# A change to a kernel

A Trainium2 kernel in raw Bass. Each change is traced through the code before it is run; then its result is given, and at the end why.

## The inputs

From the reference program:

~~~python
kernel_name = 'mk_gnn_preln_d4_gnn_r8_a6dd3f'
~~~

The reference program's inputs, by name, type and shape:

~~~text
x: float32 [6250, 64]
src: int32 [200000]
dst: int32 [200000]
edge_attr_16: float32 [200000, 16]
edge_attr_32: float32 [200000, 32]
L0_gnn_W_msg: float32 [2, 144, 128]
L0_gnn_b_msg: float32 [2, 128]
L0_gnn_W_ih: float32 [2, 192, 128]
L0_gnn_W_hh: float32 [2, 192, 64]
L0_gnn_b_ih: float32 [2, 192]
L0_gnn_b_hh: float32 [2, 192]
L1_gnn_W1: float32 [64, 128]
L1_gnn_b1: float32 [128]
L1_gnn_W2: float32 [128, 64]
L1_gnn_b2: float32 [64]
L2_gnn_W_l: float32 [64, 64]
L2_gnn_b_l: float32 [64]
L2_gnn_W_r: float32 [64, 64]
L2_gnn_W_e: float32 [16, 64]
L2_gnn_b_e: float32 [64]
L3_gnn_W1: float32 [64, 160]
L3_gnn_b1: float32 [64]
L3_gnn_W2: float32 [64, 64]
L3_gnn_b2: float32 [64]
L3_gnn_w_ih: float32 [192, 64]
L3_gnn_w_hh: float32 [192, 64]
L3_gnn_b_ih: float32 [192]
L3_gnn_b_hh: float32 [192]
~~~

## The kernel

This version passes the check below. Parts that the changes do not touch are left out, as marked.

~~~python
import concourse.bass as bass
from concourse import mybir
from contextlib import ExitStack
P = 128
N = 6250
E = 200000
H = 64
F16, F32 = 16, 32
NT = -(-N // P)
TB = 4
NB = -(-NT // TB)
NTP = NB * TB
CH = -(-E // P)
CHE = CH + 12
CHP = 13 * P
# ... lines 16 to 29 left out
SC = 6
SMAX = -(-(CH + 1) // (2 * SC))
RAW = 2 * 2 * SC
RBG = 4
RBLK = RBG * RAW
RBMAX = -(-SMAX // RBG)
EPS = 1e-5
DW = 8
WT = P // DW
NW = NT * WT
WL = 16
WK = 7
# ... lines 42 to 48 left out
DENSE = 4
# ... lines 50 to 53 left out
HX = H + 2 + E16W
# ... lines 55 to 58 left out
f16 = mybir.dt.float16
# ... lines 60 to 65 left out
AX = mybir.AxisListType.X
ds = bass.ds
def gnn(nc, D, out):
    with ExitStack() as ctx:
        def sb(name, shape, dt=f32):
            return ctx.enter_context(nc.sbuf_tensor(name, shape, dt))
        def ps(name, shape):
            return ctx.enter_context(nc.psum_tensor(name, shape, f32))
        def sem(name):
            return ctx.enter_context(nc.semaphore(name))
# ... lines 76 to 96 left out
        x = sb("x", [P, NTP, H])
        x_flat = x[:, :, :].rearrange("p t f -> p (t f)")
# ... lines 99 to 106 stand in the diff
        dinv = sb("dinv", [P, NTP])
        rcnt = sb("rcnt", [P, NTP])
        has = sb("has", [P, NTP])
        src_i = sb("src_i", [P, CHP], i32)
        dst_s = sb("dst_s", [P, CHP], i16)
        late = sb("late", [P, 2 * CHP])
        lokey = x_flat[:, CHP:2 * CHP]
        dst_i = late[:, CHP:2 * CHP].bitcast(i32)
        key_pairs = late[:, :].bitcast(f16).rearrange("p (c j) -> p c j", j=GW)
        tile_tab = sb("tile_tab", [1, NT + 1, 7], i32)
        win_tab = x_flat[0:1, 0:2 * NW].bitcast(i32).rearrange("o (t a w) -> o t a w", a=2, w=WT)
        flag = sb("flag", [1, 4], i32)
        iota_h = sb("iota_h", [P, WC], f16)
        neg_base = sb("neg_base", [P, NTP])
        pcol_i = sb("pcol_i", [P, 1], i32)
        pcol = sb("pcol", [P, 1])
# ... lines 123 to 127 left out
        zeros = sb("zeros", [P, RBLK])
# ... lines 129 to 131 left out
        W = {k: sb("sb_" + k, list(a.shape)) for k, a in D.items() if k[0] == "w"}
        scr = sb("scr", [P, 3 * CHP])
# ... lines 134 to 148 stand in the diff
        eparts_h = stat_w[:, 0:6 * SC * E16W].bitcast(bf16).rearrange(
            "p (b k j f w) -> p b k j f w", b=2, k=3, j=SC, w=2)[:, :, :, :, :, 1]
        otile = stat_w[:, 6 * SC * E16W:6 * SC * E16W + P * SC].bitcast(bf16).rearrange("p (b d j) -> p b d j", b=2, j=SC)
        visit_tab = stat_w[0:1, 0:VW * 5].bitcast(i32).rearrange("o (b a w) -> o b a w", a=5, w=4)
        group_tab = stat_w[0:1, VW * 5:VW * 5 + GL].bitcast(i32)
        ge_visit = stat_w[:, 0:VW // 2].bitcast(bf16)
        ge_here = stat_w[:, VW // 2:VW].bitcast(bf16)
        vcol = sb("vcol", [P, 4])
        vcol_h = sb("vcol_h", [P, 2], bf16)
        itiles = sb("itiles", [P, P, SC], i16)
        rowp = scr[0:1, 0:2 * P].rearrange("o (p a) -> o p a", a=2)
        rowf = scr[0:1, 2 * P:6 * P].rearrange("o (a p) -> o a p", p=P)
        rowg = scr[0:1, 10 * P:14 * P + 8].rearrange("o (a p) -> o a p", p=P + 2)[:, :, 0:P + 1]
        rowi = scr[0:1, 6 * P:10 * P].bitcast(i32).rearrange("o (a p) -> o a p", p=P)
# ... lines 163 to 176 left out
        lo_end = NT * F16 + 2 * NW + WT * P * GW // 2
        lo_words = [cand_flat[:, 0:P], cand_flat[:, P:2 * P], dif_flat[:, 0:P], dif_flat[:, P:2 * P],
                    scr[:, lo_end:lo_end + P], scr[:, lo_end + P:lo_end + 2 * P]]
        oh_lo = [a.bitcast(bf16).rearrange("p (s j) -> p s j", j=GW) for a in lo_words]
        iota_w = scr[:, NT * F16 + 2 * NW:NT * F16 + 2 * NW + WT * P * GW // 2].bitcast(f16).rearrange(
            "p (w s j) -> p w s j", w=WT, j=GW)
        last_rows = scr[:, 0:NT * F16].rearrange("p (t f) -> p t f", f=F16)
        srch = x_flat[:, 0:CHP].bitcast(i32)
# ... lines 185 to 191 stand in the diff
        rexp = dif_flat[:, RBLK:2 * RBLK]
        rmax = sb("rmax", [P, 2])
        raw0 = x_flat[:, 0:NT * RBLK // 2].bitcast(bf16)
        base = sb("base", [P, NT])
        rall = [arena[:, 8192 + k * NT * RBLK:8192 + (k + 1) * NT * RBLK].rearrange("p (t k) -> p t k", k=RBLK)
# ... lines 197 to 201 left out
        def late_part(width):
            lp[0] += width
            assert lp[0] <= 2 * CHP
            return late[:, lp[0] - width:lp[0]]
# ... lines 206 to 209 left out
        low_b = late_part(CHP // 2).bitcast(bf16)
        low_i = late[:, CHP // 2:CHP // 2 + CHP].bitcast(i32)
        row_g = late[0:1, CHP // 2 + CHP:CHP // 2 + CHP + VW]
        edge_used = [0]
        def edge_part(width):
            edge_used[0] += width
            assert edge_used[0] <= 3 * CHP
            return scr[:, edge_used[0] - width:edge_used[0]]
# ... lines 218 to 241 left out
        hT_odd = late[0:HX, 0:TB * P]
# ... lines 243 to 255 left out
        bank_z = [ps_z[0], ps_z[1], ps_t, ps_a]
        bank_w = [ps_z[0], ps_z[1], ps_t, ps_a]
# ... lines 258 to 282 stand in the diff
        s_win = sem("s_win")
        s_winf = [sem(f"s_winf{i}") for i in range(GF)]
# ... lines 285 to 312 left out
        s_ohf = [sem(f"s_ohf{b}") for b in range(2)]
        s_rawc = sem("s_rawc")
# ... lines 315 to 321 stand in the diff
        s_lgd = sem("s_lgd")
        s_hrdy = sem("s_hrdy")
# ... lines 324 to 372 left out
        def bc(ap2, n):
            return ap2.unsqueeze(2).broadcast_to([ap2.shape[0], ap2.shape[1], n])
# ... lines 375 to 377 left out
        def visits(eng, block, first, last):
            lim = [(1, NG), (0, PAD_C), (0, NT - 1), (0, NT - 1), (0, PAD_C)]
            _, vals = nc.values_load_multi_w_load_instructions(
                visit_tab[0:1, ds(block, 1), first:last, :].rearrange("o b a w -> o (b a w)"), engines=[eng.engine],
# ... lines 382 to 385 left out
        def all_visits(eng, first, last, visit):
            for n, regs in enumerate(visits(eng, 0, first, last)):
                visit(n, n, *regs)
            with eng.Fori(1, NV // 4 - 1) as i:
                for m, regs in enumerate(visits(eng, i, first, last)):
                    visit(None, m, *regs)
            for n0 in (NV // 4 * 4 - 4, NV // 4 * 4):
                for m, regs in enumerate(visits(eng, n0 // 4, first, last)):
                    if n0 + m < NV:
                        visit(n0 + m, m, *regs)
        def load_windows(eng, t, first):
            _, vals = nc.values_load_multi_w_load_instructions(
                win_tab[0:1, ds(t, 1), first:2, :].rearrange("o t a w -> o (t a w)"), engines=[eng.engine],
                min_val=0, max_val=CH, skip_runtime_bounds_check_because="chunk numbers and counts")
            lim = [(0, CH - 1), (0, GWMAX - 1)][first:]
            vals = [nc.s_assert_within(r, *lim[k // WT], skip_runtime_bounds_check_because="the search bounds it")
                    for k, r in enumerate(vals)]
            return [(k % GF, GF + k % 2, k, *vals[k::WT]) for k in range(WT)]
        def load_range(eng, t, which=(0, 1)):
            lim = [(0, CH - 1), (1, GMAX), (0, NT * GMAX), (1, SMAX), (1, RBMAX), (1, RBG), (0, CH - 1)]
            k0, k1 = which[0], which[-1] + 1
            _, vals = nc.values_load_multi_w_load_instructions(
                tile_tab[0:1, ds(t, 1), k0:k1].rearrange("o w a -> o (w a)"), engines=[eng.engine],
                min_val=0, max_val=NT * GMAX, skip_runtime_bounds_check_because="chunk numbers and counts")
# ... lines 410 to 451 stand in the diff
                sp.dma_start(a_dram[ds(t, 1), :, :].rearrange("o p c -> p (o c)"), amat_w[b]).then_inc(s_ast[b], 16)
            def stored(b):
# ... lines 454 to 463 left out
            sp.dma_start(low_i, D["dst_lin"].rearrange("(p k) -> p k", p=P)).then_inc(s_dl, 16)
            sp.dma_start(x[:, :, :], D["x_nm"].rearrange("p (t f) -> p t f", f=H)).then_inc(s_x, 16)
# ... lines 466 to 521 left out
            sp.wait_ge(s_out, 1)
            sp.sem_inc(s_out, -1)
            sp.dma_start(out, x[:, :, :].rearrange("p t f -> p (t f)")).then_inc(s_load, 16)
# ... lines 525 to 536 stand in the diff
            pool.affine_select(out=ident[:, :], in_=ident[:, :], compare_op=ALU.not_equal, fill=1.0,
                               base=0, pattern=[[-1, P]], channel_multiplier=1)
            pool.memset(ident_h[:, :], 0.0).then_inc(s_pool, 1)
            pool.wait_ge(s_pool, 1)
            pool.sem_inc(s_pool, -1)
            pool.affine_select(out=ident_h[:, :], in_=ident_h[:, :], compare_op=ALU.not_equal, fill=1.0,
                               base=0, pattern=[[-1, P]], channel_multiplier=1)
            pool.memset(zeros[:, :], 0.0)
# ... lines 545 to 551 stand in the diff
            with pool.Fori(0, NT) as t:
                lo, _, _, ng = load_range(pool, t, (0, 1, 2, 3))
                with pool.Fori(0, ng) as g:
                    c = first_chunk(pool, lo, g, 2 * SC, CH - 1)
                    for b in range(2):
                        features = e16a[:, ds(c + b * SC, SC), :]
                        pool.wait_ge(s_e3f, 1)
                        pool.sem_inc(s_e3f, -1)
                        pool.tensor_tensor(eparts[:, b, 1, :, :], features, upper(features), ALU.subtract).then_inc(s_pool, 1)
                        pool.wait_ge(s_pool, 1)
                        pool.sem_inc(s_pool, -1)
                        pool.tensor_tensor(eparts[:, b, 2, :, :], eparts[:, b, 1, :, :], eparts_h[:, b, 1, :, :],
                                           ALU.subtract).then_inc(s_e3, 1)
            pool.wait_ge(s_last, 1)
            pool.sem_inc(s_last, -1)
            for t in range(NT):
                pool.indirect_dma_start(last_rows[:, t, :], None, D["e16"],
# ... lines 569 to 571 left out
            def spread():
                pool.wait_ge(s_twd, 1)
                pool.sem_inc(s_twd, -1)
                with pool.Fori(0, NT) as t:
                    lo, ng = load_range(pool, t)
                    with pool.Fori(0, ng) as g:
                        c = first_chunk(pool, lo, g)
                        for b in range(TH):
                            pool.wait_ge(s_gf[b], 1)
                            pool.sem_inc(s_gf[b], -1)
                            pool.tensor_copy(idx_st[:, 2 * b:2 * b + 2], src_i[:, ds(c + 2 * b, 2)]).then_inc(s_idx, 1)
# ... lines 583 to 622 left out
            for g in range(NG):
                pool.wait_ge(s_free, 1)
                pool.sem_inc(s_free, -1)
                for j in range(GC):
                    pool.indirect_dma_start(
                        grow[:, g % RING, j, :], None, ptable,
                        bass.IndirectOffsetOnAxis(ap=src_i[:, g * GC + j:g * GC + j + 1], axis=0)).then_inc(s_row[g % RING], 16)
        @block.scalar
        def _(act):
# ... lines 632 to 685 left out
            act.wait_ge(s_tab, 1)
            act.sem_inc(s_tab, -1)
            act.wait_ge(s_e16, 16)
            with act.Fori(0, NT) as t:
                lo, _, _, ng, nr, n0 = load_range(act, t, (0, 1, 2, 3, 4, 5))
                def columns(g, to, at):
                    c = first_chunk(act, lo, g, 2 * SC, CH - 1)
                    for b in range(2):
                        act.wait_ge(s_e1f, 1)
                        act.sem_inc(s_e1f, -1)
                        act.copy(eparts[:, b, 0, :, :], e16a[:, ds(c + b * SC, SC), :]).then_inc(s_e1, 1)
# ... lines 697 to 710 left out
            for k in range(3):
# ... lines 712 to 714 left out
                act.copy(W[f"w_h{k}"][:, :], bank_c[k][0:HX, 0:256]).then_inc(s_wcd, 1)
# ... lines 716 to 789 left out
            def edge_rows(c, m):
                act.dma_start(dst_rows[:, m, :], low_dram[ds(c * P, GC * P)].partition_broadcast(P)).then_inc(s_db[m], 16)
# ... lines 792 to 804 left out
        def _(pe):
# ... lines 806 to 829 left out
            def edge_net():
                def new(t, m):
# ... lines 832 to 839 left out
                    for j in range(GC):
                        for p in range(3):
                            last = pe.matmul(z[:, j * H:(j + 1) * H], onehotT[:, m, j * P:(j + 1) * P],
                                             qsp[:, ds(t, 1), p * H:(p + 1) * H], start=False, stop=j == GC - 1 and p == 2)
                    last.then_inc(s_z, 1)
                def seg(m):
                    pe.wait_ge(s_rl, 1)
                    pe.sem_inc(s_rl, -1)
                    for j in range(GC):
                        last = pe.matmul(ps_d[:, m % 2, 0:3 * H], masks[:, m, :, j], msg_h[:, m, j, :, :],
                                         start=j == 0, stop=j == GC - 1)
                    last.then_inc(s_sg, 1)
# ... lines 852 to 859 left out
            def front(u, hh):
                pe.wait_ge(s_stg, 1)
                pe.sem_inc(s_stg, -1)
                if u:
                    for j in range(TB):
                        last = pe.transpose(ps_t[:, j * P:(j + 1) * P], stage[:, j, :], ident[:, :])
                if hh:
                    for j in range(TB):
                        last = pe.transpose(ps_m[0:HX, j * P:(j + 1) * P], hstage[:, j, :], ident[:, :])
                last.then_inc(s_tp, 1)
# ... lines 870 to 874 left out
            def gate_products(k, odd=False):
                g, u, hh = (ps_g_odd, uT_odd, hT_odd) if odd else (ps_g, uT, hT)
                for j in range(TB):
                    col = slice(j * P, (j + 1) * P)
                    pe.matmul(g[:, j, :], hh[:, col], W[f"w_h{k}"][:, :], start=True, stop=False)
                    last = pe.matmul(g[:, j, 0:3 * H], u[:, col], W[f"w_i{k}"][:, :], start=False, stop=True)
                last.then_inc(s_gt, 1)
# ... lines 882 to 898 left out
            def tile(k, b):
# ... lines 900 to 903 left out
                for i in range(NT):
                    last = pe.matmul(ps_z[b % 2][:, 0:3 * H], amat[b][:, i, :], hsp[k % 2][:, i, :],
                                     start=(i == 0), stop=(i == NT - 1))
                last.then_inc(s_d, 1)
# ... lines 908 to 912 left out
            def late_rows():
                pe.wait_ge(s_hst, 1)
                pe.sem_inc(s_hst, -1)
                for j in range(TB):
                    last = pe.transpose(ps_m[0:HX, j * P:(j + 1) * P], hstage[:, j, :], ident[:, :])
                last.then_inc(s_tp, 1)
            def late_products():
# ... lines 920 to 923 left out
                for j in range(TB):
                    last = pe.matmul(ps_pq[:, j, :], hT[0:H + 2, j * P:(j + 1) * P], W["w_pq"][:, :], start=True, stop=True)
                last.then_inc(s_pq, 1)
            def layer(k, first=None, second=None, hh=None, pq=False):
# ... lines 928 to 933 left out
                def gates():
# ... lines 935 to 941 left out
                    if hh is None:
                        for j in range(TB):
                            last = second(j, slice(j * P, (j + 1) * P))
                        last.then_inc(s_gt, 1)
# ... lines 946 to 987 left out
            def build_tile(t, dense=False):
                if True:
                    for i, rest, _, more in load_windows(pe, t, 1):
                        pe.wait_ge(s_winf[i], 1)
                        pe.sem_inc(s_winf[i], -1)
                        def group(u):
                            pe.wait_ge(s_wsem, 1)
                            pe.sem_inc(s_wsem, -1)
                            for j in range(GW):
                                m = pe.matmul(bank_w[i][:, 0:WC], oh_lo[u][:, :, j], oh_hi[:, u, j, :],
# ... lines 998 to 1000 left out
                        with pe.If(more):
                            with pe.Fori(0, more):
                                for u in (GF, GF + 1) if dense else (rest,):
# ... lines 1004 to 1009 stand in the diff
            pe.sem_inc(s_tab, -1)
            pe.wait_ge(s_vt, 1)
# ... lines 1012 to 1016 left out
            def stats_tile(t, i):
# ... lines 1018 to 1022 left out
                with pe.Fori(0, ng):
                    for b in range(2):
# ... lines 1025 to 1028 left out
                        for j in range(SC):
# ... lines 1030 to 1035 left out
                        for j in range(SC):
                            m = pe.matmul(sums, otile[:, b, :, j], eparts_h[:, b, :, j, :], start=False, stop=False)
                        m.then_inc(s_ohf[b], 1)
                pe.matmul(sums, zrow_h[0:1, 0:P], zrow_h[0:1, 0:3 * E16W], start=False, stop=True).then_inc(s_st, 1)
            with pe.Fori(0, NT // 2) as i:
# ... lines 1041 to 1046 stand in the diff
                pe.matmul(bank_c[k][:, 256:256 + 3 * H], W[f"w_a{k}"][:, :], W[f"w_i{k}"][:, :], start=True,
                          stop=True).then_inc(s_wc, 1)
            pe.wait_ge(s_wcd, 3)
# ... lines 1050 to 1052 left out
            with pe.Fori(0, DENSE) as t:
                build_tile(t, True)
            with pe.Fori(DENSE, NT) as t:
# ... lines 1056 to 1058 left out
            for b in range(NB):
# ... lines 1060 to 1062 left out
                for j in range(TB):
                    last = pe.transpose((ps_m, ps_acc)[b % 2][0:H, j * P:(j + 1) * P], aux[:, b * TB + j, :], ident[:, :])
                last.then_inc(s_tp, 1)
# ... lines 1066 to 1070 left out
            pe.matmul(ps_d[0:1, 0, 0:VW], vcol_h[:, 0:1], ge_visit, start=True, stop=True)
            pe.matmul(ps_d[0:1, 1, 0:VW], vcol_h[:, 1:2], ge_visit, start=True, stop=True)
            pe.matmul(ps_m[0:1, 0:GL], vcol_h[:, 1:2], ge_here[:, 0:GL], start=True, stop=True).then_inc(s_rows, 1)
# ... lines 1074 to 1078 left out
            pe.matmul(ps_m[0:1, 0:1], ones_c[:, :], lohi[:, 7:8], start=True, stop=True).then_inc(s_flag1, 1)
# ... lines 1080 to 1103 left out
        def _(v):
            def link(ins):
                ins.then_inc(s_v, 1)
                v.wait_ge(s_v, 1)
                v.sem_inc(s_v, -1)
            def block_of(buf, b):
                return buf[:, ds(b * TB, TB), :]
            def norm():
                link(v.reduce_sum(mu[:, :], x[:, :, :], AX))
                link(v.tensor_scalar(mu[:, :], mu[:, :], 1.0 / H, None, ALU.mult))
                v.tensor_tensor(pair[:, :, H:], x[:, :, :], bc(mu[:, :], H), ALU.subtract).then_inc(s_sq, 1)
# ... lines 1115 to 1161 left out
            def edge_net():
# ... lines 1163 to 1167 left out
                def turned(m):
                    v.wait_ge(s_db[m], 16)
                    v.sem_inc(s_db[m], -16)
                    v.tensor_scalar(onehotT[:, m, :], dst_rows[:, m, :], pcol[:, 0:1], None, ALU.is_equal).then_inc(s_ohT, 1)
# ... lines 1172 to 1179 left out
                def visit(n, m, g1, c2, t2, before):
# ... lines 1181 to 1198 left out
                    v.tensor_tensor(msg[:, m, :, 1, :], msg[:, m, :, 0, :], msg_h[:, m, :, 0, :], ALU.subtract).then_inc(s_v, 1)
# ... lines 1200 to 1206 left out
                    v.tensor_tensor(msg[:, m, :, 2, :], msg[:, m, :, 1, :], msg_h[:, m, :, 1, :], ALU.subtract).then_inc(s_rl, 1)
# ... lines 1208 to 1350 left out
            def split(parts, rows, rest, scale=1.0):
                v.sem_inc(s_sp1, 1)
                for t0, t1 in SPLIT:
                    v.wait_ge(s_sp2, 1)
                    v.sem_inc(s_sp2, -1)
                    v.scalar_tensor_tensor(out=rest[:, t0:t1, :], in0=rows[:, t0:t1, :], scalar=scale,
                                           in1=parts[:, t0:t1, 0:H], op0=ALU.mult, op1=ALU.subtract).then_inc(s_sp1, 1)
                for t0, t1 in SPLIT:
                    v.wait_ge(s_sp2, 1)
                    v.sem_inc(s_sp2, -1)
                    v.tensor_tensor(rest[:, t0:t1, :], rest[:, t0:t1, :], parts[:, t0:t1, H:2 * H],
                                    ALU.subtract).then_inc(s_sp1, 1)
# ... lines 1363 to 1389 left out
            def first_sums():
# ... lines 1391 to 1393 left out
                def tile(t, b):
# ... lines 1395 to 1399 left out
                    link(v.tensor_reduce(pair[:, ds(t, 1), 0:H],
                                         ps_z[b % 2][:, 0:3 * H].rearrange("p (k f) -> p f k", k=3), AX, ALU.add))
# ... lines 1402 to 1406 left out
            def build_tile(t, b, dense=False):
                v.wait_ge(s_keys, 1)
                v.sem_inc(s_keys, -1)
                for i, rest, k, lo, more in load_windows(v, t, 0):
                    def group(c, u):
                        v.wait_ge(s_woh[u], 1)
                        v.sem_inc(s_woh[u], -1)
                        v.tensor_tensor(oh_lo[u], iota_w[:, k, :, :],
                                        key_pairs[:, ds(c + b * CHP, 1), :].broadcast_to([P, P, GW]), ALU.is_equal)
# ... lines 1416 to 1420 left out
                    with v.If(more):
                        with v.Fori(0, more) as g:
                            if dense:
                                for a in range(2):
                                    group(first_chunk(v, lo + (GW + a * GW), g, 2 * GW, CHB - GW), GF + a)
# ... lines 1426 to 1433 stand in the diff
            v.tensor_scalar(cidx0[:, :], cidx[:, 0:RBMAX], float(P * 2 * SC * RBG), float(-P * 2 * SC * RBG),
# ... lines 1435 to 1445 stand in the diff
            link(v.tensor_scalar(lohi[:, 5:6], pcol[:, :], float(P // 2 - 1), None, ALU.add))
            link(v.tensor_copy(pw_i[:, 3:4], lohi[:, 5:6]))
            link(v.tensor_scalar(pw_i[:, 1:2], pw_i[:, 3:4], 23, None, ALU.logical_shift_left))
# ... lines 1449 to 1481 stand in the diff
            link(v.tensor_scalar(rowf[:, 3, :], rowf[:, 3, :], float(-(-(1 << 16) // (2 * SC))), None, ALU.mult))
            link(v.tensor_copy(rowi[:, 2, :], rowf[:, 3, :]))
            link(v.tensor_scalar(rowi[:, 0, :], rowi[:, 2, :], 16, None, ALU.arith_shift_right))
            link(v.tensor_copy(rowf[:, 0, :], rowi[:, 0, :]))
            link(v.tensor_scalar(rowf[:, 2, :], rowf[:, 2, :], float(GC - 1), None, ALU.add))
# ... lines 1487 to 1490 left out
            link(v.tensor_scalar(rowf[:, 3, :], rowf[:, 0, :], float(RBG - 1), None, ALU.add))
            link(v.tensor_copy(rowi[:, 2, :], rowf[:, 3, :]))
            link(v.tensor_scalar(rowi[:, 3, :], rowi[:, 2, :], 2, None, ALU.arith_shift_right))
# ... lines 1494 to 1510 stand in the diff
                link(v.tensor_scalar(rowi[:, 3, :], rowi[:, 2, :], 14, None, ALU.arith_shift_right))
                link(v.tensor_copy(to, rowi[:, 3, :]))
            here, last, ahead = rowg[:, 1, 0:P], rowg[:, 3, 1:], rowg[:, 3, 0:P]
            sixths(here, rowp[:, :, 0])
            link(v.tensor_scalar(rowf[:, 3, :], rowp[:, :, 1], 1.0, -1.0, ALU.max, ALU.add))
            v.memset(rowg[:, 3, 0:1], -1.0)
            v.memset(rowf[:, 1, :], 1.0)
            sixths(last, rowf[:, 3, :])
            link(v.tensor_tensor(last, last, here, ALU.max))
            v.tensor_tensor(rowg[:, 2, 0:P], ahead, here, ALU.subtract)
            link(v.tensor_tensor(rowf[:, 2, :], last, here, ALU.subtract))
            link(v.tensor_tensor_scan(rowf[:, 3, :], rowf[:, 2, :], rowf[:, 1, :], 0.0, ALU.add, ALU.add))
            link(v.scalar_tensor_tensor(out=rowg[:, 0, 0:P], in0=rowf[:, 3, :], scalar=-1.0, in1=rowf[:, 2, :],
                                        op0=ALU.add, op1=ALU.subtract))
            link(v.tensor_scalar(rowg[:, 2, 0:NT], rowg[:, 2, 0:NT], 1.0, None, ALU.add))
# ... lines 1526 to 1532 stand in the diff
                v.sem_inc(s_st, -1)
                v.tensor_reduce(aux[:, ds(t, 1), 0:E16W], ps_d[:, i, 0:3 * E16W].rearrange("p (k f) -> p f k", k=3),
                                AX, ALU.add).then_inc(s_stf[i], 1)
                v.tensor_copy(base[:, ds(t, 1)], cidx[:, ds(lo, 1)])
                with v.If(v.snap(nr - 1)):
# ... lines 1538 to 1540 left out
                    with v.Fori(1, nr) as r:
                        link(v.tensor_scalar(rkey_i, raw[:, ds(r * RBLK, RBLK)].bitcast(i32), 23, None,
                                             ALU.logical_shift_right))
                        link(v.tensor_copy(rexp, rkey_i))
                        link(v.scalar_tensor_tensor(out=rsel, in0=rexp, scalar=cidx0[:, ds(r, 1)], in1=rkey,
                                                    op0=ALU.add, op1=ALU.add))
                        link(v.scalar_tensor_tensor(out=rsel, in0=rexp, scalar=1.0,
                                                    in1=rsel, op0=ALU.is_ge, op1=ALU.mult))
                        link(v.reduce_max(rmax[:, 1:2], rsel, AX))
                        link(v.tensor_tensor(rmax[:, 0:1], rmax[:, 0:1], rmax[:, 1:2], ALU.max))
                    link(v.tensor_scalar(last_f[:, ds(t, 1)], rmax[:, 0:1], cidx[:, ds(lo, 1)], None, ALU.add))
            def stats_tile(t, before_it):
                lo, _, _, ng, nr = load_range(v, t, (0, 1, 2, 3, 4))
                link(v.tensor_scalar(itiles[:, :, :], itiles[:, :, :], float(P), None, ALU.add))
                def group(g):
                    c = first_chunk(v, lo, g, 2 * SC, CH - 1)
                    for b in range(2):
# ... lines 1558 to 1561 left out
                        v.tensor_tensor(otile[:, b, :, :], dst_s[:, ds(c + b * SC, SC)].unsqueeze(1).broadcast_to([P, P, SC]),
                                        itiles[:, :, :], ALU.is_equal).then_inc(s_oh, 1)
                group(0)
                before_it()
                with v.If(v.snap(nr - 1)):
                    with v.Fori(1, nr) as r:
                        link(v.tensor_copy(raw[:, ds(r * RBLK, RBLK)], zeros[:, :]))
# ... lines 1569 to 1576 left out
            with v.Fori(0, NT // 2) as i:
                stats_tile(i * 2 + 1, lambda: stats_end(i * 2, 0))
                stats_tile(i * 2 + 2, lambda: stats_end(i * 2 + 1, 1))
# ... lines 1580 to 1586 stand in the diff
            v.tensor_scalar(ge_visit, iota_h[:, 0:VW], vcol[:, 0:1], None, ALU.is_ge)
            v.tensor_scalar(ge_here, iota_h[:, 0:VW], vcol[:, 1:2], None, ALU.is_ge).then_inc(s_ge, 1)
            link(v.tensor_copy(rall[0], raw0.rearrange("p (t k) -> p t k", k=RBLK)))
            link(v.tensor_scalar(rall[1].bitcast(i32), rall[0].bitcast(i32), 23, None, ALU.logical_shift_right))
            link(v.tensor_copy(rall[0], rall[1].bitcast(i32)))
            link(v.tensor_tensor(rall[1], rall[0], rkey.unsqueeze(1).broadcast_to([P, NT, RBLK]), ALU.add))
            link(v.scalar_tensor_tensor(out=rall[1], in0=rall[0], scalar=1.0, in1=rall[1], op0=ALU.is_ge, op1=ALU.mult))
            link(v.reduce_max(rstd[:, 0:NT], rall[1], AX))
# ... lines 1595 to 1601 stand in the diff
            v.wait_ge(s_sqd, 1)
            v.sem_inc(s_sqd, -1)
# ... lines 1604 to 1608 left out
            link(v.tensor_scalar(last_f[:, :], last_f[:, :], 0.0, float(E - 1), ALU.max, ALU.min))
            link(v.tensor_copy(last_i[:, :], last_f[:, :]))
            v.sem_inc(s_last, 1)
            v.tensor_scalar(dsub, dst_i, 3, 26, ALU.bitwise_and, ALU.logical_shift_left)
            link(v.tensor_scalar(dsel, dst_i[:, 0:CHB], 2, 1, ALU.logical_shift_right, ALU.bitwise_and))
            link(v.tensor_scalar(dsub, dsub, ONES_F, None, ALU.bitwise_or))
            link(v.tensor_tensor(dst_word[:, :, 1], dsub_f[:, 0:CHB], dsel, ALU.mult))
            v.tensor_scalar(srch, src_i[:, :], P - 1, None, ALU.bitwise_and)
            link(v.tensor_tensor(dst_word[:, :, 0], dsub_f[:, 0:CHB], dst_word[:, :, 1], ALU.subtract))
            link(v.tensor_scalar(dsub, dst_i, 3, None, ALU.logical_shift_right))
            link(v.tensor_scalar(lokey, dsub, float(P), None, ALU.mult))
            link(v.tensor_tensor(lokey, lokey, srch, ALU.add))
            link(v.tensor_scalar(srch, src_i[:, :], 7, None, ALU.logical_shift_right))
            for w in range(WT):
                v.tensor_scalar(iota_w[:, w, :, :], bc(iota_h[:, 0:P], GW), float(w * P), None, ALU.add)
# ... lines 1624 to 1635 stand in the diff
            with v.Fori(0, DENSE // 2) as i:
                build_tile(i * 2, 0, True)
                build_tile(i * 2 + 1, 1, True)
            with v.Fori(DENSE // 2, NT // 2) as i:
# ... lines 1640 to 1644 left out
            link(v.tensor_tensor(aux[:, 0:NT, 32:32 + F16], last_rows, bc(has[:, 0:NT], F16), ALU.mult))
            link(v.tensor_copy(aux[:, :, 48:49], has[:, :].unsqueeze(2)))
            v.memset(aux[:, :, 49:50], 1.0).then_inc(s_stg, 1)
# ... lines 1648 to 1654 left out
            link(v.reduce_max(lohi[:, 6:7], ored, AX))
            v.tensor_scalar(lohi[:, 7:8], lohi[:, 6:7], 1.0, None, ALU.min).then_inc(s_or, 1)
# ... lines 1657 to 1719 left out
def kernel(**inputs):
# ... lines 1721 to 1723 left out
    I = {k: np.asarray(a) for k, a in inputs.items()}
    def edges(a, pad):
# ... lines 1726 to 1770 left out
    D = {k: nc.dram_tensor("in_" + k, a.shape, mybir.dt.from_np(a.dtype), kind="ExternalInput").ap()
# ... lines 1772 to 1777 left out
~~~

## The check

Each version is built for the chip and then run in the instruction-level simulator with its race detector on. The run must end, and the outputs must be finite and agree with the reference within bounds. A version can fail by a data race, a semaphore race, a deadlock, NaN or inf, wrong values, a read of memory that it has not written, or a refusal by the build. The simulator fills memory that was never written with NaN and refuses most reads of bytes that still belong to an earlier tile.

## Change 1, to the kernel above

~~~diff
--- before.py
+++ after.py
@@ -99,8 +99,6 @@
         h = sb("h", [P, NTP, H])
         aux = h
         h_flat = h[:, :, :].rearrange("p t f -> p (t f)")
-        cmin = h_flat[:, 0:CHP]
-        cmax = h_flat[:, CHP:2 * CHP]
         deg = sb("deg", [P, NTP])
         mu = sb("mu", [P, NTP])
         rstd = sb("rstd", [P, NTP])
@@ -134,15 +132,11 @@
         hsp = [a.bitcast(bf16).rearrange("p (t f) -> p t f", f=3 * H) for a in (scr[:, 0:NT * 3 * H // 2], hsp_odd)]
         raw = scr[:, 0:2 * CHP]
         cidx_i = scr[:, 0:CHP].bitcast(i32)
-        cpick = scr[:, CHP:2 * CHP]
-        cidx_f = scr[:, 0:CHP]
         cidx = scr[:, 2 * CHP:3 * CHP]
         mm13 = sb("mm13", [P, 2, 13])
         mu4 = sb("mu4", [P, TB])
         rstd4 = sb("rstd4", [P, TB])
         lohi = sb("lohi", [P, 8])
-        wlohi = sb("wlohi", [P, WK, 2])
-        wedge = sb("wedge", [P, 2, WK])
         onehot = sb("onehot", [P, GC, P], bf16)
         stat_w = sb("stat_w", [P, VW * 5 + GL])
         eparts = stat_w[:, 0:6 * SC * E16W].rearrange("p (b k j f) -> p b k j f", b=2, k=3, j=SC)
@@ -185,7 +179,11 @@
         dsub = lokey.bitcast(i32)
         dsub_f = lokey
         dsel = dst_word[:, :, 0].bitcast(i32)
-        roww = scr[0:1, NT * F16:NT * F16 + 2 * NW]
+        bound_words = [a[:, k * (NW // 2):(k + 1) * (NW // 2)] for a, n in ((scr, 8), (stat_w, 4), (late, 4)) for k in range(n)]
+        bounds = [a.bitcast(bf16) for a in bound_words]
+        edges = x_flat[:, NT * RBLK // 2:NT * RBLK // 2 + NW // 2].bitcast(f16)
+        first_row = late[0:1, 0:NW]
+        end_row = late[0:1, NW:2 * NW]
         rkey_i = cand_flat[:, 0:RBLK].bitcast(i32)
         rkey = cand_flat[:, RBLK:2 * RBLK]
         rsel = dif_flat[:, 0:RBLK]
@@ -258,25 +256,18 @@
         bank_c = [ps_t, ps_a, ps_m]
         table = nc.dram_tensor("table", (NT * P, 3 * H), bf16).ap()
         ptable = nc.dram_tensor("ptable", (NT * P, H), f32).ap()
-        wlohi_dram = nc.dram_tensor("wlohi_dram", (P * WK, 2), f32).ap()
         a_dram = nc.dram_tensor("a_dram", (NT, P, TC // 4), f32).ap()
-        mm_dram = nc.dram_tensor("mm_dram", (2, CHP), f32).ap()
         low_dram = nc.dram_tensor("low_dram", (CHP * P,), bf16).ap()
-        lohi_dram = nc.dram_tensor("lohi_dram", (P, 2), f32).ap()
         s_x = sem("s_x")
         s_load = sem("s_load")
         s_cst = sem("s_cst")
         s_cst2 = sem("s_cst2")
         s_mm = sem("s_mm")
-        s_mmd = sem("s_mmd")
-        s_mmb = sem("s_mmb")
-        s_lh = sem("s_lh")
-        s_lhd = sem("s_lhd")
-        s_lhr = sem("s_lhr")
+        s_dst = sem("s_dst")
+        s_zero = sem("s_zero")
+        s_bnd = sem("s_bnd")
+        s_bndf = sem("s_bndf")
         s_tab = sem("s_tab")
-        s_wl = sem("s_wl")
-        s_wld = sem("s_wld")
-        s_wlr = sem("s_wlr")
         s_wsem = sem("s_wsem")
         s_keys = sem("s_keys")
         s_woh = [sem(f"s_woh{i}") for i in range(GS)]
@@ -315,7 +306,6 @@
         s_rawz = sem("s_rawz")
         s_raw0 = sem("s_raw0")
         s_st = sem("s_st")
-        s_st2 = sem("s_st2")
         s_stf = [sem("s_stf0"), sem("s_stf1")]
         s_last = sem("s_last")
         s_lg = sem("s_lg")
@@ -410,42 +400,24 @@
             return [nc.s_assert_within(vals[k - k0], *lim[k], skip_runtime_bounds_check_because="the search bounds it")
                     for k in which]
         consts = [k for k in D if k[0] == "w"]
-        n_load = 3 + len(consts)
+        n_load = 2 + len(consts)
         dst_cm = arena[:, 0:13 * P].bitcast(i32)
         consts = [k for k in D if k[0] == "w"]
-        n_load = 3 + len(consts)
+        n_load = 2 + len(consts)
         SPLIT = [(0, 13), (13, 26), (26, 39), (39, NT)]
         PT_B = 8
         PT_SPLIT = [(0, PT_B * TB), (PT_B * TB, NT)]
         block = ctx.enter_context(nc.Block())
         @block.sync
         def _(sp):
+            sp.dma_start(dst_cm, D["dst_lin"].rearrange("(p k) -> p k", p=P)).then_inc(s_dst, 16)
+            sp.dma_start(dst_i[:, :], D["dstT"]).then_inc(s_load, 16)
             sp.dma_start(src_i[:, :], D["srcT"]).then_inc(s_load, 16)
-            sp.dma_start(dst_i[:, :], D["dstT"]).then_inc(s_load, 16)
-            sp.dma_start(dst_cm, D["dst_lin"].rearrange("(p k) -> p k", p=P)).then_inc(s_load, 16)
-            for k in consts:
-                sp.dma_start(W[k][:, :], D[k]).then_inc(s_load, 16)
             sp.wait_ge(s_mm, 1)
             sp.sem_inc(s_mm, -1)
             sp.dma_start(arena[:, :], D["e16p"]).then_inc(s_e16, 16)
-            sp.dma_start(mm_dram.rearrange("a (p k) -> p a k", p=P), mm13[:, :, :]).then_inc(s_mmd, 16)
-            sp.wait_ge(s_mmd, 16)
-            sp.dma_start(cmin, mm_dram[0, :].partition_broadcast(P)).then_inc(s_mmb, 16)
-            sp.dma_start(cmax, mm_dram[1, :].partition_broadcast(P)).then_inc(s_mmb, 16)
-            sp.wait_ge(s_lh, 1)
-            sp.sem_inc(s_lh, -1)
-            sp.dma_start(lohi_dram, lohi[:, 0:2]).then_inc(s_lhd, 16)
-            sp.wait_ge(s_lhd, 16)
-            sp.dma_start(rowp[:, :, :], lohi_dram.rearrange("(o p) a -> o p a", o=1)).then_inc(s_lhr, 16)
-            sp.wait_ge(s_tab, 1)
-            sp.sem_inc(s_tab, -1)
-            sp.wait_ge(s_wl, 1)
-            sp.sem_inc(s_wl, -1)
-            sp.dma_start(wlohi_dram.rearrange("(p k) a -> p k a", k=WK), wlohi[:, :, :]).then_inc(s_wld, 16)
-            sp.wait_ge(s_wld, 16)
-            sp.wait_ge(s_st2, 1)
-            sp.sem_inc(s_st2, -1)
-            sp.dma_start(roww, wlohi_dram[0:NW, :].rearrange("(o w) a -> o (w a)", o=1)).then_inc(s_wlr, 16)
+            for k in consts:
+                sp.dma_start(W[k][:, :], D[k]).then_inc(s_load, 16)
             def store(t, b):
                 sp.wait_ge(s_at[b], 1)
                 sp.sem_inc(s_at[b], -1)
@@ -525,12 +497,14 @@
             sp.wait_ge(s_load, 16 * (n_load + 1))
         @block.gpsimd
         def _(pool):
+            pool.iota(pcol_i[:, :], [[0, 1]], base=0, channel_multiplier=1)
+            pool.iota(cidx_i, [[1, CHP]], base=1, channel_multiplier=0)
+            pool.iota(rkey_i.rearrange("p (k o) -> p k o", o=2), [[P, RBLK // 2], [0, 2]], base=1,
+                      channel_multiplier=0).then_inc(s_cst, 1)
+            pool.memset(vcol_h[:, 0:1], 1.0)
             for s in (s_gtf, s_rzf, *s_rawf, *s_ohf, *s_stf, s_accf, s_df, *s_gf, *s_seg, *s_woh, *s_winf, *s_atf, *s_alf, s_qf):
                 pool.sem_inc(s, 1)
             pool.sem_inc(s_df, 1)
-            pool.iota(pcol_i[:, :], [[0, 1]], base=0, channel_multiplier=1)
-            pool.iota(cidx_i, [[1, CHP]], base=1, channel_multiplier=0)
-            pool.iota(rkey_i.rearrange("p (k o) -> p k o", o=2), [[P, RBLK // 2], [0, 2]], base=1, channel_multiplier=0)
             pool.memset(ident[:, :], 0.0).then_inc(s_pool, 1)
             pool.wait_ge(s_pool, 1)
             pool.sem_inc(s_pool, -1)
@@ -545,7 +519,8 @@
             pool.memset(zrow_h[:, :], 0.0)
             pool.memset(ones_c[:, :], 1.0)
             pool.memset(flag[:, :], 0)
-            pool.memset(lohi[:, :], 0.0).then_inc(s_cst, 1)
+            pool.memset(aux[:, :, :], 0.0)
+            pool.memset(raw0, 0.0).then_inc(s_zero, 1)
             pool.wait_ge(s_tab, 1)
             pool.sem_inc(s_tab, -1)
             pool.wait_ge(s_e16, 16)
@@ -1004,6 +979,15 @@
                                     group(u)
                         pe.matmul(bank_w[i][:, 0:1], zrow_h[0:1, 0:P], zrow_h[:, 0:1], start=False,
                                   stop=True).then_inc(s_win, 1)
+            pe.wait_ge(s_cst, 1)
+            for k in range(13):
+                pe.wait_ge(s_bnd, k + 1)
+                for a in range(2):
+                    for half in range(2):
+                        m = pe.matmul(bank_w[2 * a + half][0:1, 0:NW // 2], vcol_h[:, 0:1],
+                                      bounds[k % 8 * 2 + a][:, half * (NW // 2):(half + 1) * (NW // 2)],
+                                      start=k == 0, stop=k == 12)
+                m.then_inc(s_bndf, 1)
             pe.wait_ge(s_cst2, 1)
             pe.sem_inc(s_cst2, -1)
             pe.wait_ge(s_tab, 1)
@@ -1041,6 +1025,7 @@
                 stats_tile(i * 2, 0)
                 stats_tile(i * 2 + 1, 1)
             stats_tile(NT - 1, 0)
+            pe.wait_ge(s_load, 16 * n_load)
             for k in range(3):
                 pe.matmul(bank_c[k][0:HX, 0:256], ident[0:HX, 0:HX], W[f"w_h{k}"][:, :], start=True, stop=False)
                 pe.matmul(bank_c[k][0:HX, 0:3 * H], W[f"w_x{k}"][:, :], W[f"w_i{k}"][:, :], start=False, stop=True)
@@ -1426,8 +1411,18 @@
                             else:
                                 group(first_chunk(v, lo + GW, g, GW, CHB - GW), rest)
             v.wait_ge(s_cst, 1)
-            v.wait_ge(s_load, 16 * n_load)
             link(v.tensor_copy(cidx, cidx_i))
+            v.tensor_scalar(edges, cidx[:, 0:NW], float(DW), float(-DW), ALU.mult, ALU.add)
+            v.wait_ge(s_dst, 16)
+            v.tensor_reduce(mm13[:, 0, :], dst_cm.rearrange("p (k e) -> p k e", e=P), AX, ALU.min)
+            link(v.tensor_reduce(mm13[:, 1, :], dst_cm.rearrange("p (k e) -> p k e", e=P), AX, ALU.max))
+            v.sem_inc(s_mm, 1)
+            link(v.tensor_scalar(mm13[:, 0, :], mm13[:, 0, :], float(1 - DW), None, ALU.add))
+            for k in range(13):
+                if k >= 8:
+                    v.wait_ge(s_bndf, k - 7)
+                v.tensor_scalar(bounds[k % 8 * 2], edges, mm13[:, 1, k:k + 1], None, ALU.is_gt)
+                v.tensor_scalar(bounds[k % 8 * 2 + 1], edges, mm13[:, 0, k:k + 1], None, ALU.is_ge).then_inc(s_bnd, 1)
             v.tensor_scalar(iota_h[:, :], cidx[:, 0:WC], -1.0, None, ALU.add)
             v.tensor_scalar(tbase[:, :], cidx[:, 0:NTP], float(P), float(-P), ALU.mult, ALU.add)
             v.tensor_scalar(neg_base[:, :], cidx[:, 0:NTP], float(-WT * P), float(WT * P), ALU.mult, ALU.add)
@@ -1435,11 +1430,9 @@
                             ALU.mult, ALU.add)
             v.tensor_copy(pcol[:, :], pcol_i[:, :])
             v.tensor_copy(rkey, rkey_i)
-            v.tensor_copy(itiles[:, :, :], bc(cidx[:, 0:P], SC))
-            link(v.tensor_copy(dst_s[:, :], dst_i))
-            link(v.tensor_scalar(itiles[:, :, :], itiles[:, :, :], float(-(P + 1)), None, ALU.add))
-            v.tensor_reduce(mm13[:, 0, :], dst_cm.rearrange("p (k e) -> p k e", e=P), AX, ALU.min)
-            v.tensor_reduce(mm13[:, 1, :], dst_cm.rearrange("p (k e) -> p k e", e=P), AX, ALU.max).then_inc(s_mm, 1)
+            link(v.tensor_copy(itiles[:, :, :], bc(cidx[:, 0:P], SC)))
+            v.tensor_scalar(itiles[:, :, :], itiles[:, :, :], float(-(P + 1)), None, ALU.add)
+            v.tensor_scalar(cidx, cidx, float(P), float(-P), ALU.mult, ALU.add)
             link(v.tensor_copy(pw_i[:, 0:1], pcol_i[:, :]))
             link(v.tensor_scalar(pw_i[:, 2:3], pcol_i[:, :], 1, None, ALU.bitwise_and))
             link(v.tensor_copy(lohi[:, 4:5], pw_i[:, 2:3]))
@@ -1449,33 +1442,16 @@
             link(v.tensor_tensor(pwf[:, 1:2], pw_i[:, 1:2].bitcast(f32), lohi[:, 4:5], ALU.mult))
             link(v.tensor_tensor(pwf[:, 0:1], pw_i[:, 1:2].bitcast(f32), pwf[:, 1:2], ALU.subtract))
             v.tensor_copy(pw[:, :], pwf[:, :]).then_inc(s_cst2, 1)
-            link(v.tensor_scalar(lohi[:, 2:3], pcol[:, :], float(P), None, ALU.mult))
-            link(v.tensor_scalar(lohi[:, 3:4], lohi[:, 2:3], float(P - 1), None, ALU.add))
-            for k in range(WK):
-                last = v.tensor_scalar(wedge[:, 0, k:k + 1], pcol[:, :], float(WK * DW), float(k * DW), ALU.mult, ALU.add)
-            link(last)
-            link(v.tensor_scalar(wedge[:, 1, :], wedge[:, 0, :], float(DW - 1), None, ALU.add))
-            v.wait_ge(s_mmb, 32)
-            for k in range(WK):
-                link(v.scalar_tensor_tensor(out=cpick, in0=cmin, scalar=wedge[:, 1, k:k + 1], in1=cidx,
-                                            op0=ALU.is_le, op1=ALU.mult))
-                link(v.reduce_max(wlohi[:, k, 1:2], cpick, AX))
-            link(v.scalar_tensor_tensor(out=cpick, in0=cmin, scalar=lohi[:, 3:4], in1=cidx,
-                                        op0=ALU.is_le, op1=ALU.mult))
-            link(v.reduce_max(lohi[:, 1:2], cpick, AX))
-            link(v.tensor_scalar(cidx, cidx, -1.0, float(CHP + 1), ALU.mult, ALU.add))
-            for k in range(WK):
-                link(v.scalar_tensor_tensor(out=cpick, in0=cmax, scalar=wedge[:, 0, k:k + 1], in1=cidx,
-                                            op0=ALU.is_ge, op1=ALU.mult))
-                link(v.reduce_max(wlohi[:, k, 0:1], cpick, AX))
-            link(v.tensor_scalar(wlohi[:, :, 0], wlohi[:, :, 0], -1.0, float(CHP), ALU.mult, ALU.add))
-            v.tensor_scalar(wlohi[:, :, 0], wlohi[:, :, 0], float(CH - 1), None, ALU.min).then_inc(s_wl, 1)
-            link(v.scalar_tensor_tensor(out=cpick, in0=cmax, scalar=lohi[:, 2:3], in1=cidx,
-                                        op0=ALU.is_ge, op1=ALU.mult))
-            link(v.reduce_max(lohi[:, 0:1], cpick, AX))
-            link(v.tensor_scalar(lohi[:, 0:1], lohi[:, 0:1], -1.0, float(CHP), ALU.mult, ALU.add))
-            v.tensor_scalar(lohi[:, 0:1], lohi[:, 0:1], float(CH - 1), None, ALU.min).then_inc(s_lh, 1)
-            v.wait_ge(s_lhr, 16)
+            v.wait_ge(s_load, 32)
+            v.tensor_copy(dst_s[:, :], dst_i)
+            v.wait_ge(s_bndf, 13)
+            for half in range(2):
+                cols = slice(half * (NW // 2), (half + 1) * (NW // 2))
+                v.tensor_scalar(first_row[:, cols], bank_w[half][0:1, 0:NW // 2], float(CH - 1), None, ALU.min)
+                v.tensor_copy(end_row[:, cols], bank_w[2 + half][0:1, 0:NW // 2])
+            link(v.memset(rowp[:, :, :], 0.0))
+            v.tensor_copy(rowp[:, 0:NT, 0], first_row.rearrange("o (t w) -> o t w", w=WT)[:, :, 0])
+            link(v.tensor_copy(rowp[:, 0:NT, 1], end_row.rearrange("o (t w) -> o t w", w=WT)[:, :, WT - 1]))
             link(v.tensor_tensor(rowf[:, 2, :], rowp[:, :, 1], rowp[:, :, 0], ALU.subtract))
             link(v.tensor_scalar(rowf[:, 2, :], rowf[:, 2, :], 1.0, None, ALU.max))
             link(v.tensor_scalar(rowf[:, 3, :], rowf[:, 2, :], float(2 * SC - 1), None, ALU.add))
@@ -1494,17 +1470,16 @@
             link(v.memset(rowf[:, 1, :], 0.0))
             link(v.tensor_tensor_scan(rowf[:, 3, :], rowf[:, 2, :], rowf[:, 1, :], 0.0, ALU.add, ALU.add))
             link(v.memset(tile_tab[:, :, :], 0))
-            v.memset(raw0, 0.0)
             v.memset(last_f[:, :], 0.0)
             v.tensor_scalar(tile_tab[:, 0:NT, 5], rowf[:, 0, 0:NT], float(RBG), None, ALU.min)
             v.tensor_copy(tile_tab[:, 0:NT, 3], rowi[:, 0, 0:NT])
-            link(v.tensor_scalar(cidx, cidx, float(-P), float(P * CHP), ALU.mult, ALU.add))
             v.tensor_copy(tile_tab[:, 0:NT, 0], rowp[:, 0:NT, 0])
             v.tensor_copy(tile_tab[:, 0:NT, 1], rowi[:, 1, 0:NT])
             v.tensor_copy(tile_tab[:, 1:NT + 1, 2], rowf[:, 3, 0:NT])
             v.tensor_copy(tile_tab[:, 0:NT - 1, 6], rowp[:, 1:NT, 0])
             link(v.tensor_copy(tile_tab[:, 0:NT, 4], rowi[:, 3, 0:NT]))
-            v.sem_inc(s_tab, 4)
+            v.wait_ge(s_zero, 1)
+            v.sem_inc(s_tab, 3)
             def sixths(to, of):
                 link(v.tensor_scalar(rowf[:, 2, :], of, float(-(-(1 << 14) // GC)), None, ALU.mult))
                 link(v.tensor_copy(rowi[:, 2, :], rowf[:, 2, :]))
@@ -1526,7 +1501,9 @@
             v.memset(rowg[:, 2, NT:P], 0.0)
             link(v.memset(rowg[:, 0, NT:P], FAR))
             v.sem_inc(s_vt, 1)
-            link(v.memset(aux[:, :, :], 0.0))
+            link(v.tensor_tensor(end_row, end_row, first_row, ALU.subtract))
+            link(v.tensor_scalar(end_row, end_row, 1.0, -1.0, ALU.max, ALU.add))
+            link(v.tensor_scalar(end_row[:, 0:DENSE * WT], end_row[:, 0:DENSE * WT], 2.0, None, ALU.add))
             def stats_end(t, i):
                 lo, _, _, _, nr = load_range(v, t, (0, 1, 2, 3, 4))
                 v.wait_ge(s_st, 1)
@@ -1580,7 +1557,6 @@
             stats_end(NT - 1, 0)
             v.wait_ge(s_raw0, 1)
             v.sem_inc(s_raw0, -1)
-            v.memset(vcol_h[:, 0:1], 1.0)
             v.tensor_scalar(itiles[:, :, :], itiles[:, :, :], float(-P * (NT - 1)), None, ALU.add)
             link(v.tensor_copy(vcol[:, 0:3], ps_acc[:, 0:3]))
             v.tensor_copy(vcol_h[:, 1:2], vcol[:, 2:3])
@@ -1595,7 +1571,6 @@
             link(v.tensor_tensor(rstd[:, 0:NT], rstd[:, 0:NT], base[:, :], ALU.add))
             link(v.tensor_tensor(last_f[:, 0:NT], last_f[:, 0:NT], rstd[:, 0:NT], ALU.max))
             link(v.tensor_scalar(last_f[:, :], last_f[:, :], float(-(P // 2)), None, ALU.add))
-            v.sem_inc(s_st2, 1)
             link(v.tensor_copy(deg[:, :], aux[:, :, F16]))
             link(v.tensor_scalar(dinv[:, :], deg[:, :], 1.0, None, ALU.add))
             v.reciprocal(dinv[:, :], dinv[:, :]).then_inc(s_sq, 1)
@@ -1624,12 +1599,8 @@
             for a in range(0, CHB, CHB // 4):
                 link(v.tensor_tensor(src_hot[:, a:a + CHB // 4, :], bc(srch[:, a:a + CHB // 4], NT),
                                      iota_h[:, 0:NT].unsqueeze(1).broadcast_to([P, CHB // 4, NT]), ALU.is_equal))
-            v.wait_ge(s_wlr, 16)
-            rw = roww.rearrange("o (w a) -> o w a", a=2)
-            link(v.tensor_tensor(rw[:, :, 1], rw[:, :, 1], rw[:, :, 0], ALU.subtract))
-            link(v.tensor_scalar(rw[:, :, 1], rw[:, :, 1], 1.0, -1.0, ALU.max, ALU.add))
-            link(v.tensor_scalar(rw[:, 0:DENSE * WT, 1], rw[:, 0:DENSE * WT, 1], 2.0, None, ALU.add))
-            link(v.tensor_copy(win_tab.rearrange("o t a w -> o t w a"), rw.rearrange("o (t w) a -> o t w a", w=WT)))
+            v.tensor_copy(win_tab[:, :, 0, :], first_row.rearrange("o (t w) -> o t w", w=WT))
+            link(v.tensor_copy(win_tab[:, :, 1, :], end_row.rearrange("o (t w) -> o t w", w=WT)))
             v.tensor_scalar(win_tab[:, 0:DENSE, 1, :], win_tab[:, 0:DENSE, 1, :], 2, None, ALU.arith_shift_right)
             link(v.tensor_scalar(win_tab[:, DENSE:, 1, :], win_tab[:, DENSE:, 1, :], 1, None, ALU.arith_shift_right))
             v.sem_inc(s_build, 2)
~~~

### Trace

1. The hunks, in order.
- Declarations: `cmin`, `cmax`, `cpick`, `cidx_f`, `wlohi`, `wedge`, `roww`, three DRAM scratch tensors and ten semaphores go.
- New views: `bounds` (16 views of 392 words: 8 in `scr`, 4 in `stat_w`, 4 in `late`), `edges` in `x_flat`, `first_row` and `end_row` in `late[0:1]`.
- New semaphores `s_dst`, `s_zero`, `s_bnd`, `s_bndf`; `n_load` drops by one.
- SP: `dst_cm` on `s_dst`; `dst_i` and `src_i` on `s_load`; the `W` loads move behind the `s_mm` wait; the DRAM round trips go.
- Pool: the iotas come first and raise `s_cst`; `vcol_h[:, 0:1]` is set next; `aux` and `raw0` memsets raise `s_zero`; the `lohi` memset goes.
- PE: 13 rounds of 4 matmuls into `bank_w`; a later wait on `s_load`.
- Vector: builds `edges`, `mm13`, `bounds`; reads the banks into `first_row` and `end_row`; fills `rowp` and `win_tab`; `s_tab` gets 3.

2. Numbers. NT = 49, WT = 16, NW = 784, NW//2 = 392, CH = 1563, CHP = 1664, RBLK = 96.
- `scr` bounds 0 to 7: words 0 to 3136.
- `late` bounds 12 to 15: words 0 to 1568.
- `cidx_i` is `scr` words 0 to 1664, `cidx` words 3328 to 4992, `dst_i` is `late` words 1664 to 3328.
- `edges` is `x_flat` words 2352 to 2744; `raw0` is words 0 to 2352.
- `first_row` and `end_row` cover `late` words 0 to 1568 of partition 0.

3. Do the bounds overwrite live data? Bounds 0 to 4 overlap `cidx_i`, but `link(v.tensor_copy(cidx, cidx_i))` finishes before them. `cidx` and `dst_i` lie above the bounds, and `edges` starts where `raw0` ends, so the Pool memset misses it. `first_row` overlaps bounds 12 to 15 and `rowp` overlaps bound 0. Both are written after `v.wait_ge(s_bndf, 13)`, when PE has read everything.

4. Slot reuse. Trip k writes bounds `k % 8 * 2` and `+ 1`, then raises `s_bnd`. Trip 8 reuses 0 and 1 after `s_bndf >= 1`; trip 12 reuses 8 and 9 after `s_bndf >= 5`, PE's round 4. Each semaphore has one producer and is never decremented. The Trainium skill, page "TensorE: Matmul & The Clock Gate", states that matmuls complete in program order, so an increment on the last of four covers the round. `start=k == 0` is given once per bank, in four separate tensors, with 392 fp32 columns, under 512.

5. Same-engine reads on Vector. `edges` is written without `link`, but the `link` on the max reduce comes before the first read. The in-place add on `mm13[:, 0, :]` also follows that link. `first_row` and `end_row` are written before `link(v.memset(rowp...))` and read after it. These close only if a link on a later instruction also covers earlier ones on the engine. Unchanged lines rest on the same rule, for example `v.memset(rowg[:, 3, 0:1], -1.0)` before the links in `sixths`.

6. Who writes `vcol_h[:, 0:1]` before its first read? The Pool lines are:
- `pool.iota(rkey_i...).then_inc(s_cst, 1)`
- `pool.memset(vcol_h[:, 0:1], 1.0)`, with no increment.

PE's first lines are `pe.wait_ge(s_cst, 1)`, `pe.wait_ge(s_bnd, 1)`, then a matmul that reads `vcol_h[:, 0:1]`. `s_cst` fires when the iota completes, one instruction before the memset, so it does not cover it.

Does `s_bnd` carry the order? Vector's waits before the first `s_bnd` are `s_cst`, `s_v` and `s_dst`. `s_dst` comes from SP's first DMA, which waits on nothing. None of these follows the memset. The later Pool signals `s_pool` and `s_zero` do follow it, but Pool consumes `s_pool` itself. Vector waits on `s_zero` only after `s_bndf >= 13`.

The new PE block stands directly before `pe.wait_ge(s_cst2, 1)`, after the function definitions, and no printed line gives PE an earlier wait. Lines 806 to 829 are left out. The Pool write and the PE read of `vcol_h[:, 0:1]` are unordered on every schedule. In time the memset lands long before, since PE sits behind a DMA, two reductions and more, so the bytes are written and the fault shows as a race, not as an unwritten read.

7. Can different increments meet `v.wait_ge(s_load, 32)`? `dst_i` and `src_i` each add 16. The `W` loads are issued after `s_mm`, which Vector raises before this wait, so their increments can be in flight at the same time. The Trainium skill, page "DMA: Bandwidth & Descriptors", warns that completion is not FIFO per issuing engine. It also warns that DMAs sharing a semaphore can fill each other's count. So 32 can be reached with increments of `W` loads among the 32, with `dst_i` unfinished when `tensor_copy(dst_s, dst_i)` reads it.

This is a real semaphore race. When does it arise? The `W` DMAs issue after the 16 raised by each earlier load may already have landed, and nothing on SP has waited for 32. Vector reaches the wait after all 13 trips. The first `W` increment lands about a DMA latency after `s_mm`, behind the large `e16p` load. PE's first matmul needs only the add and two compares after `s_mm`, so it most likely comes sooner than either.

8. Other readers of Pool's constants. `s_cst` no longer covers `ident`, `zeros`, `zrow_h`, `ones_c` or `flag`. All precede `s_zero`, which Vector waits on before `v.sem_inc(s_tab, 3)`, and PE, ACT and Pool wait on `s_tab`. The count of 3 matches those three once SP's wait is gone. `lohi` columns 4 to 7 are each written before their printed reads. The initial credits are raised before `s_zero` too.

9. Values. `edges` = 8w in f16, up to 6264; spacing is 4 above 4096, so multiples of 8 are exact. The first count is chunks with max < 8w, the second is chunks with min − 7 ≤ 8w. For sorted destinations these equal the old first index and end index. Counts up to 1664 are exact in fp32. The old `cidx` went from c+1 to CHP−c to `P*c`; the new line gives `P*(c+1) − P`, the same value. It runs after the link on the `itiles` copy.

10. The `W` loads. PE waits `16 * n_load`, the full count of inputs, before the `bank_c` matmuls. The uses of `W` on ACT and Vector in lines left out cannot be checked.

11. Weighing. The unordered Pool write and PE read of `vcol_h[:, 0:1]` holds on every schedule and is met at PE's first matmul, before Vector reaches the `s_load` wait. The ambiguous `s_load >= 32` wait ranks second. The forecast is a data race on `vcol_h`.

Verdict before the run: it fails with a data race (chance of passing: 7 in 100).

### Result

The version failed with a data race.

~~~text
RaceCondition: Single-core race (core 0)
READ(vcol_h) without proper synchronization with prior op WRITE(vcol_h) which is Pool instruction #9, but this READ is only synchronized with Pool instructions through #8.
Prior Instruction I-680 :  PL Memset out=[dt.bfloat16@vcol_h_set:[[2, 128], [1, 1]]] mode=Const constant=16256 
Current Instruction I-7880 :  PE Matmult wait:S[s_bnd]>=1 out=[dt.float32@ps_zz_set:[[1024, 1], [1, 392]]] in=[dt.bfloat16@scr_set:[[9984, 128], [1, 392]], dt.bfloat16@vcol_h_set:[[2, 128], [1, 1]]] start_tensor_calc=True stop_tensor_calc=False tile_size=(128, 32) tile_position=(0, 0) 
  Fil
~~~

## Trying a fix

Step 6 found it: I-680 is the Pool memset, instruction #9; I-7880 is PE's first `vcol_h` read; `s_cst` covers only #8. The increment must move from the iota to that memset. Step 7's `s_load` race needs SP to wait for 32 before the `W` loads.

~~~diff
--- before.py
+++ after.py
@@ -417,4 +417,5 @@
             sp.sem_inc(s_mm, -1)
             sp.dma_start(arena[:, :], D["e16p"]).then_inc(s_e16, 16)
+            sp.wait_ge(s_load, 32)
             for k in consts:
                 sp.dma_start(W[k][:, :], D[k]).then_inc(s_load, 16)
@@ -501,6 +502,6 @@
             pool.iota(cidx_i, [[1, CHP]], base=1, channel_multiplier=0)
             pool.iota(rkey_i.rearrange("p (k o) -> p k o", o=2), [[P, RBLK // 2], [0, 2]], base=1,
-                      channel_multiplier=0).then_inc(s_cst, 1)
-            pool.memset(vcol_h[:, 0:1], 1.0)
+                      channel_multiplier=0)
+            pool.memset(vcol_h[:, 0:1], 1.0).then_inc(s_cst, 1)
             for s in (s_gtf, s_rzf, *s_rawf, *s_ohf, *s_stf, s_accf, s_df, *s_gf, *s_seg, *s_woh, *s_winf, *s_atf, *s_alf, s_qf):
                 pool.sem_inc(s, 1)
~~~

`s_cst` now follows the memset as well as the iotas, so PE's read and Vector's reads are both covered; its count stays 1. SP's wait puts every `W` increment after the two that Vector's 32 counts, and no load waits on a later one, so no deadlock arises. The remaining risk is in left-out lines: early readers of `W` or of Pool's constants, or a view that overlaps `first_row` and `end_row` in `late`. A pass is likely. Chance of passing: 77 in 100.

The patched version passed the check.

The pass bears out the cause: with the increment of `s_cst` on the memset, PE's read is ordered after it. The patch cures the fault; it was not run on a chip. The second hunk, `sp.wait_ge(s_load, 32)`, is not proven by a run of its own. It gives up issuing the `W` loads while `dst_i` and `src_i` are in flight. "Needs" is too strong there, since a separate semaphore would also serve. "Must" is too strong as well: the memset could instead have been placed before the iota that carries the increment.

## Why change 1 failed

The rule is the message's: a wait covers the producing engine only up to the instruction that carries the increment. In the passing kernel this memset ran on Vector, ahead of the increment of `s_ge`; PE's matching wait is not printed.

The Trainium skill, page "Trainium Architecture — The Big Picture", calls unsynchronized access by two engines a real hazard. On a chip the short memset would likely land long before PE clears a DMA and two reductions, so whether harm would show is unsettled (not run).

The trace in hindsight. Step 6 decided it. Three details of the trace do not hold, and none bears on the verdict. Step 1 counts ten removed semaphores, but the diff removes nine: `s_mmd`, `s_mmb`, `s_lh`, `s_lhd`, `s_lhr`, `s_wl`, `s_wld`, `s_wlr` and `s_st2`. Step 3 has `first_row` overlap bounds 12 to 15, but its words 0 to 784 cover bounds 12 and 13 only, and `end_row` covers 14 and 15. Step 4's four separate tensors are unsupported: the message puts the first output in `ps_zz`, whose row of 1024 fp32 spans two banks, and the declarations are not printed.

The message settles step 6's reservation about PE's left-out lines, and it agrees with step 11's ranking, as the `vcol_h` race is the one reported.

Step 7's fault holds by the code, but no run shows it failing. An increment that a `wait_ge` did not count is safe when it is ordered after the wait, or after the increments that the wait counted. The `W` increments were ordered after neither; in the patched version SP's wait orders them after the two that are counted.

Step 5 rested on a link covering earlier Vector instructions, supported by unchanged lines, and step 10 rested on left-out lines. The patched version leaves the links and the readers of `W` as they were, though its `W` loads start after one more wait, and it passes.

To carry over. When a compute instruction's write moves to another engine or another place, check that each reader on another engine waits, directly or through other engines, on an increment carried by the write, by a later compute instruction or drain of its engine, or by a later instruction of its engine behind a wait or drain that covers the write. A wait on an increment carried by an earlier instruction does not cover the write.
